# A change to a kernel

A Trainium2 kernel in raw Bass for eight cores. Each change is traced through the code before it is run; then its result is given, and at the end why.

## The inputs

The reference program's inputs, by name, type and shape, before any split over the cores:

~~~text
L0_attn_hidden_states: float32 [8, 2048, 1024]
L0_attn_Wq: float32 [256, 1024]
L0_attn_Wk: float32 [256, 1024]
L0_attn_Wv: float32 [1024, 1024]
L0_attn_Wo: float32 [1024, 1024]
L0_attn_g_weight: float32 [64]
L0_ffn_W1: float32 [4096, 1024]
L0_ffn_b1: float32 [4096]
L0_ffn_W2: float32 [1024, 4096]
L0_ffn_b2: float32 [1024]
~~~

## The kernel

This version passes the check below. Parts that the changes do not touch are left out, as marked.

~~~python
import contextlib
import math
import numpy as np
import concourse.bass as bass
import concourse.mybir as mybir
from concourse.bass_utils import run_bass_kernel_spmd
F32 = mybir.dt.float32
BF16 = mybir.dt.bfloat16
AF = mybir.ActivationFunctionType
ALU = mybir.AluOpType
AX = mybir.AxisListType.X
T = 2048
D = 1024
E = 64
FF = 4096
NT = 16
KD = 8
NI = 32
NJ = 32
SC = 1.0 / math.sqrt(32.0)
BI = 4.0 / math.sqrt(32.0)
KB = 1024
SBUF_BASE = 16512
EMPTIED_BY = {"q": "D", "k": "D", "qk": "D", "qg": "A", "qv": "AD", "s": "A",
              "vk": "AD", "v": "A", "kx": "A", "q2": "A", "vv": "A", "v1": "A", "t": "A",
              "wo": "D", "th": "D"}
TH_SLOT = 26
def ln_tile(i):
    return {0: 5, 1: 6, 2: 8, 3: 9}.get(i, i + 7 if i <= 8 else None)
LN_LATE = {0: 4, 2: 7, 4: 10}
def turned_first(i):
    t = ln_tile(i - 1) if i else None
    return () if t is None else (t,)
def turned_late(i):
    return (LN_LATE[i],) if i in LN_LATE else ()
def own_unit(n):
    if 16 <= n < 28:
        return ("kx", n)
    return ("v", n) if n % 16 == 15 else ("vk", n)
def side_unit(i):
    B, ph = i // 4, i % 4
    if i < 16:
        base = 16 + 4 * (B - 1)
        if B == 0:
            return (None, None, ("qk", 1), ("qg", 1))[ph]
        return (("vv", base), ("qk", B + 1), ("qv", B + 1), ("v1", base + 3))[ph]
    elif B < 7 and ph in (1, 2):
        return (("qk", "qg")[ph - 1], B + 1)
    return None
def side_value(B):
    return 16 + 4 * (B - 2) + 2
def value_unit(n):
    if not 16 <= n < 28:
        return own_unit(n)
    m, r = divmod(n - 16, 4)
    return (("vv", n), ("vv", n - 1), ("qv", m + 2), ("v1", n))[r]
def square_unit(B):
    return ("qv" if 2 <= B <= 4 else "qg", B)
N_FIRST = 17
N_SETUP = 26
# ... lines 61 to 79 left out
UNITS = unit_table()
UID = {u: n for n, u in enumerate(UNITS)}
A_DONE = []
D_DONE = []
# ... lines 84 to 86 left out
PAIR_NO = [(n - UID[("s", 31)]) % 2 for n in range(len(UNITS))]
# ... lines 88 to 91 left out
LAST_ON_PAIR = [max([m for m in range(n) if PAIR_NO[m] == PAIR_NO[n]], default=None)
                for n in range(len(UNITS))]
LOADS = [("a1", n) for n in range(16)] + [("t1", n) for n in range(12)]
# ... lines 95 to 97 left out
LID = {x: n for n, x in enumerate(LOADS)}
STG = [n % 2 for n in range(28)] + [None] * (len(LOADS) - 28)
# ... lines 100 to 103 left out
ORD = [STG[:n + 1].count(STG[n]) for n in range(len(LOADS))]
GP_Q = {3: 1, 6: 2, 10: 3, 14: 4, 18: 5, 22: 6, 26: 7}
GP_LOADS = {8: [0, 1], 25: [16], 26: [17], 30: [18]}
# ... lines 107 to 110 left out
T_PE = 4
# ... lines 112 to 114 left out
def updates(i):
    return i + 1 if i < 15 else i
NU = 16
NG = 2 * NU
PRODUCTS = ("P1", "P7", "P5", "P6", "P2", "P4", "P3")
def up_order():
    order = []
    for g in range(NG):
        for name in PRODUCTS:
            if name not in ("P7", "P4"):
                order.append((g, name))
            elif g >= 2:
                order.append((g - 1, name))
        if g == 0:
            order += [(0, "P7"), (0, "P4")]
    return order + [(NG - 1, "P7"), (NG - 1, "P4")]
UP_NO = {x: n + 1 for n, x in enumerate(up_order())}
DOWN_NO = {}
# ... lines 133 to 138 left out
OUT = []
# ... lines 140 to 145 left out
SUMMED = [n for n in range(8, 32) if OUT[n][0] in ("C22", "C12")]
SUM_NO = {n: k + 1 for k, n in enumerate(SUMMED)}
COPY_NO = {n: k + 1 for k, n in enumerate(n for n in range(32) if n not in SUM_NO)}
def out_no(q, name):
    return 4 * q + [x[0] for x in OUT[4 * q:4 * q + 4]].index(name)
LAST_OF = {"C11": "P2", "C22": "P7", "C12": "P3", "C21": "P4"}
ROW_SUM_AT = {21: "T1", 23: "T2", 25: "T4", 27: "T3"}
SIGN_AT = {20: 0, 22: 1, 24: 2, 26: 3, 28: 4, 29: 5, 30: 6, 31: 7}
def build_program():
    nc = bass.Bass("TRN2", target_bir_lowering=False)
    x_d = nc.dram_tensor("x", [T, D], F32, kind="ExternalInput").ap()
    wqk_d = nc.dram_tensor("wqk", [2, 128, KD, 256], F32, kind="ExternalInput").ap()
    wv_d = nc.dram_tensor("wv", [2, KD, 128, 512], F32, kind="ExternalInput").ap()
    wo_d = nc.dram_tensor("wo", [KD, 2, 128, 512], F32, kind="ExternalInput").ap()
    g_d = nc.dram_tensor("g128", [128, 1], F32, kind="ExternalInput").ap()
    w1_d = nc.dram_tensor("w1r", [16, 4, 128, 512], F32, kind="ExternalInput").ap()
    b1_d = nc.dram_tensor("b1r", [128, 32], F32, kind="ExternalInput").ap()
    w2_d = nc.dram_tensor("w2r", [16, 4, 128, 512], F32, kind="ExternalInput").ap()
    b2_d = nc.dram_tensor("b2r", [1, D], F32, kind="ExternalInput").ap()
    out_d = nc.dram_tensor("out", [T, D], F32, kind="ExternalOutput").ap()
    h_scr = nc.dram_tensor("h_scr", [NJ, 128, 4, 256], BF16, kind="Internal").ap()
    def at(name, shape, dt, off_kb):
        return nc.alloc_sbuf_tensor_at(name, shape, dt,
                                       offset=SBUF_BASE + int(off_kb * KB))
# ... lines 170 to 192 left out
    hS = {"S1": at("hS1", [128, 16, 128], BF16, 200),
          "S2": at("hS2", [128, 16, 128], BF16, 184),
          "S4": at("hS4", [128, 16, 128], BF16, 32)}
    ds5 = at("ds5", [128, 512], F32, 180)
    du2 = at("du2", [128, 512], F32, 182)
    ob = at("ob", [128, 6, 512], F32, 36)
    rst = at("rst", [128, 3, D], F32, 64)
    wqk = at("wqk_sb", [128, 2, KD, 256], BF16, 76)
    wv = at("wv_sb", [128, 2, KD, 512], BF16, 84)
    xr = at("xr", [128, 4, D], F32, 60)
    xn_tm = at("xn_tm", [128, 2, D], BF16, 200)
    ident = at("ident", [128, 128], BF16, 196.25)
    hio = at("hio", [128, 8], F32, 48.25)
    htmp = at("htmp", [128, 8], F32, 48.5)
    hmask = at("hmask", [128, 8], F32, 48.75)
    wo = at("wo_sb", [128, KD, D], BF16, 100)
    yT = at("yT", [128, NT, KD, 128], BF16, 116)
    qblk = at("qblk", [128, 2, 8, 512], BF16, 148)
    qkT = at("qkT", [128, 2, 2, 512], BF16, 164)
    vk = at("vk", [128, 2, 1024], BF16, 168)
    v2 = at("v2", [128, 12, 512], BF16, 48)
    kf0 = at("kf0", [128, 2, 8, 8, 16], BF16, 172)
    kf1 = at("kf1", [128, 2, 2, 128], BF16, 176)
    qf0 = at("qf0", [128, 2, 8, 128], BF16, 177)
    Am = at("Am", [128, 2, 8, 128], BF16, 181)
    qf1 = at("qf1", [128, 2, 2, 512], BF16, 185)
    st0 = at("st0", [128, 512], BF16, 189)
    st1 = at("st1", [128, 2, 256], BF16, 190)
    ysq = at("ysq", [128, 512], BF16, 191)
    ytm = at("ytm", [128, 2, 512], BF16, 192)
    L0 = at("L0", [128, 8, 8, 16], BF16, 194)
    L1 = at("L1", [128, 8, 8], BF16, 196)
    KX = at("KX", [128, 8, 64], BF16, 196.5)
    tril05 = at("tril05", [128, 128], BF16, 197.75)
    tio = at("tio", [128, 8, 16], F32, 198)
    Ix = at("Ix", [128, 8, 25], BF16, 198.5)
    Bh = at("Bh", [128, 8], F32, 199)
    mio = at("mio", [128, 2, 4], F32, 199.25)
    mtmp = at("mtmp", [128, 4], F32, 199.5)
    m1 = at("m1", [128, 2, 4], F32, 199.75)
    C_G, C_EPS, C_BI, C_Z, C_O, C_J = 0, 1, 2, 3, 4, 12
    C_S1, C_S2, C_TH, C_T1, C_T1N, C_T2, C_T2N = 5, 6, 7, 8, 9, 10, 11
    C_A1, C_A2 = 16, 32
    C_B1 = 48
    C_ST = 80
    C_MV = 104
    C_SD = 108
    C_RC = 110
    C_SS = 112
    C_SR = 128
    C_RI = 144
    C_ONES = 256
    def cc(col, n=1):
        return consts[:, col:col + n]
    nc.const_aps.register(F32, 0.0, cc(C_Z))
    nc.const_aps.register(F32, 1.0, cc(C_O))
    pSS = nc.alloc_psum_tensor("pSS", [128, 1024], F32)
    pST = nc.alloc_psum_tensor("pST", [128, 1024], F32)
    pY = nc.alloc_psum_tensor("pY", [128, 1024], F32)
    pW = nc.alloc_psum_tensor("pW", [128, 1024], F32)
    def set_of(g):
        return (pSS, pST) if g == 0 or g % 2 else (pW, pY)
    def set_before(g):
        return {0: None, 1: 0, 2: None}.get(g, g - 2)
    def up_bank(g, name):
        v, w = set_of(g)
        return {"C11": v[:, 0:512], "C12": v[:, 512:1024],
                "C21": w[:, 0:512], "C22": w[:, 512:1024]}[name]
    def down_bank(q, name):
        v, w = (pSS, pST) if q % 2 else (pW, pY)
        return {"C11": v[:, 0:512], "C12": v[:, 512:1024],
                "C21": w[:, 0:512], "C22": w[:, 512:1024]}[name]
    def h_part(q, u, par, half):
        return hP[u // 8][:, q % 4, 2 * (u % 8) + par, half, :]
    def h_parts(q, jh, par, half):
        return hP[jh][:, q % 4, par:16:2, half, :]
    def bank(key, half=0):
        t = (pSS, pW, pY)[PAIR_NO[UID[key]]]
        return t[:, 512 * half:512 * half + 512]
    def banks(key):
        return (pSS, pW, pY)[PAIR_NO[UID[key]]][:]
    ctx = contextlib.ExitStack()
    def S(name):
        return ctx.enter_context(nc.semaphore(name))
    class Ring:
        def __init__(self, name, k):
            self.s = [S(f"{name}{n}") for n in range(k)]
        def inc(self, dma, i):
            dma.then_inc(self.s[i % len(self.s)], 16)
        def wait_done(self, e, i):
            e.wait_ge(self.s[i % len(self.s)], 16 * (i // len(self.s) + 1))
    dC = S("dC"); dB2 = S("dB2"); dX = Ring("dX", 4); dA2 = Ring("dA2", 3)
    dQK = [S("dQK0"), S("dQK1")]; dV0 = [S("dV0a"), S("dV0b")]; dV1 = [S("dV1a"), S("dV1b")]; dWO = S("dWO")
    dQS = S("dQS"); dQP = S("dQP"); dQR = S("dQR"); dYT = Ring("dYT", 2); dXC = Ring("dXC", 4)
    dRS = Ring("dRS", 3); dO = Ring("dO", 6)
    dL = [S(f"dL{n}") for n in range(6)]
    sIO = S("sIO"); gMK = S("gMK"); sMS = S("sMS"); sSU = S("sSU")
    sLB = S("sLB"); sLA = S("sLA"); sLS = S("sLS"); sLR = S("sLR"); sXN = S("sXN")
    pWU = S("pWU"); pYD = S("pYD"); pU = S("pU")
    pTH = S("pTH"); pT = S("pT"); pP = S("pP"); pD = S("pD"); pDU = S("pDU")
    aT = S("aT"); aW = S("aW"); aYS = S("aYS"); aRS = S("aRS"); aS0 = S("aS0")
    sA1 = S("sA1"); sA1D = S("sA1D"); sA2 = [S("sA2a"), S("sA2d")]; sSG = S("sSG"); sRW = S("sRW"); aG = S("aG")
    aSD = S("aSD"); aS5 = S("aS5"); aU2 = S("aU2")
    aDS = S("aDS"); aE = S("aE"); aD5 = S("aD5"); aDU = S("aDU")
    dQM = S("dQM"); dW = S("dW"); dKF = S("dKF"); dRD = S("dRD"); dRC = S("dRC")
    dNM = S("dNM"); dS1 = S("dS1"); sTR = S("sTR"); sTH = S("sTH"); sTC = S("sTC")
    sWOG = S("sWOG"); sT1 = S("sT1"); sT2 = S("sT2"); sTA = S("sTA")
    dRB = S("dRB");  dOE = S("dOE");
    dC12 = S("dC12"); dC22 = S("dC22"); sTS = S("sTS")
    sWA = S("sWA"); sWS = S("sWS"); sTW = S("sTW"); sTWA = S("sTWA"); sHA = S("sHA")
    sH = {"S1": S("sH1"), "S2": S("sH2"), "S3": S("sH3"), "S4": S("sH4")}
    dHS = [S("dHS0"), S("dHS1")]; dHL = Ring("dHL", 8)
    def load_done(e, key):
        n = LID[key]
        e.wait_ge(dL[STG[n]], 16 * ORD[n])
    def unit_filled(e, key):
        e.wait_ge(pWU, UID[key] + 1)
    def unit_emptied(e, key):
        if "A" in EMPTIED_BY[key[0]]:
            e.wait_ge(aW, A_DONE[UID[key]])
        if "D" in EMPTIED_BY[key[0]]:
            e.wait_ge(dW, D_DONE[UID[key]])
    def bank_free(e, key):
        m = LAST_ON_PAIR[UID[key]]
        if m is not None:
            unit_emptied(e, UNITS[m])
    def q_ready(e, B):
        unit_emptied(e, ("qk" if B else "q", B))
    def k_ready(e, B):
        unit_emptied(e, ("qk" if B else "k", B))
    TURN = (pW, pSS, pST, pY)
    def product(e, g, name):
        e.wait_ge(pP, UP_NO[(g, name)])
    def down_product(e, q, name):
        e.wait_ge(pD, DOWN_NO[(q, name)])
    def bank_left(e, q, name):
        n = out_no(q, name)
        if n in COPY_NO:
            e.wait_ge(aE, COPY_NO[n])
        else:
            e.wait_ge(dOE, SUM_NO[n])
    def slot_free(e, n):
        if n >= 6:
            dO.wait_done(e, n - 6)
        else:
            e.wait_ge(sT2, 16)
    def turned(e, t):
        if t < T_PE:
            e.wait_ge(aT, t + 1)
        else:
            unit_emptied(e, ("t", t))
    Q_SHARE = 4
    def values(n):
        return v2[:, n - 16, :] if 16 <= n < 28 else vk[:, n % 2, 0:512]
    def q_block(e, B, heads, done):
        q_ready(e, B)
        for h in heads:
            e.dma_start(out=qblk[16 * h:16 * h + 16, B % 2, h, :],
                        in_=qkT[16 * h:16 * h + 16, B % 2, 0, :]).then_inc(done, 16)
    def sync_stream(e):
        def x_in(t):
            dX.inc(e.dma_start(out=xr[:, t % 4, :],
                               in_=x_d[t * 128:(t + 1) * 128, :]), t)
        def x_next(t):
            e.wait_ge(sXN, t + 1)
            if t == 0:
                e.wait_ge(dQK[0], 16)
            elif t <= 2:
                e.wait_ge(dV0[t - 1], 16)
            if t + 4 < NT:
                x_in(t + 4)
        for t in range(4):
            x_in(t)
        e.dma_start(out=cc(C_G), in_=g_d).then_inc(dC, 16)
        e.dma_start(out=consts[:, C_B1:C_B1 + 32], in_=b1_d).then_inc(dC, 16)
        def q_raw(B):
            q_ready(e, B)
            for g in range(2):
                e.dma_start(out=qf1[64:128, B % 2, g, :],
                            in_=qkT[64 * g:64 * g + 64, B % 2, 0, :]).then_inc(dQR, 16)
        def y_out(i):
            e.wait_ge(dNM, i + 1)
            if i >= 2:
                dYT.wait_done(e, i - 2)
            dYT.inc(e.dma_start(
                out=yT[:, i % 16, 4 * (i // 16):4 * (i // 16) + 4, :],
                in_=ytm[:, i % 2, :].rearrange("p (b i) -> p b i", b=4, i=128),
                transpose=True), i)
        def x_copy(t):
            dXC.inc(e.dma_start(out=out_d[t * 128:(t + 1) * 128, :],
                                in_=x_d[t * 128:(t + 1) * 128, :]), t)
        for t in range(3):
            x_next(t)
        e.wait_ge(sMS, 4)
        q_raw(0)
        for t in (3, 4):
            x_next(t)
        for i in range(NI):
            if i >= 1:
                y_out(i - 1)
            if i and i in LN_LATE:
                x_next(LN_LATE[i])
            if ln_tile(i) is not None:
                x_next(ln_tile(i))
            if side_unit(i) is not None and side_unit(i)[0] == "qk":
                q_block(e, i // 4 + 1, range(8 - Q_SHARE), dQS)
                q_raw(i // 4 + 1)
            if 5 <= i < 21:
                x_copy(i - 5)
        y_out(31)
        def a2_in(n):
            if n >= 3:
                e.wait_ge(sA2[(n - 3) % 2], (n - 3) // 2 + 1)
            else:
                unit_filled(e, ("wo", 31))
            dA2.inc(e.dma_start(
                out=stg2[n % 3][:].rearrange("p (m f) -> p m f", m=4, f=512),
                in_=w2_d[n].rearrange("m p f -> p m f")), n)
        for n in range(16):
            a2_in(n)
        for n in range(26, 32):
            dO.wait_done(e, n)
    def gp_stream(e):
        e.iota(tio[:].rearrange("p a b -> p (a b)"), [[1, 128]], base=0,
               channel_multiplier=-1,
               allow_small_or_imprecise_dtypes=True).then_inc(sIO, 1)
        e.iota(hio[:], [[-16, 8]], base=0, channel_multiplier=1,
               allow_small_or_imprecise_dtypes=True).then_inc(sIO, 1)
        e.iota(mio[:, 0, :], [[-8, 4]], base=0, channel_multiplier=1,
               allow_small_or_imprecise_dtypes=True).then_inc(sIO, 1)
        e.iota(mio[:, 1, :], [[-16, 4]], base=-64, channel_multiplier=1,
               allow_small_or_imprecise_dtypes=True).then_inc(sIO, 1)
        e.wait_ge(sSU, N_FIRST)
        e.memset(m1[:], 0.0).then_inc(sMS, 1)
        e.memset(kf1[:].rearrange("p a g t -> p (a g t)"), 1.0).then_inc(sMS, 1)
        e.memset(qf1[:].rearrange("p a g t -> p (a g t)"), 1.0).then_inc(sMS, 1)
        e.memset(qblk[:, 1, :, :].rearrange("p h t -> p (h t)").bitcast(F32),
                 0.0).then_inc(sMS, 1)
        for t in range(3):
            dX.wait_done(e, t)
        e.dma_start(out=wqk[:, 0, :, :], in_=wqk_d[0]).then_inc(dQK[0], 16)
        dX.wait_done(e, 3)
        for n in range(2):
            e.dma_start(out=wv[:, 0, 4 * n:4 * n + 4, :],
                        in_=wv_d[0, 4 * n:4 * n + 4].rearrange("k p f -> p k f")
                        ).then_inc(dV0[n], 16)
        def wo_in(n):
            e.dma_start(
                out=wo[:, 2 * n:2 * n + 2, :].rearrange("p k (h f) -> p (k h) f",
                                                        h=2, f=512),
                in_=wo_d[2 * n:2 * n + 2].rearrange("k h p f -> p (k h) f")
            ).then_inc(dWO, 16)
        def load(n):
            kind, u = LOADS[n]
            before = [m for m in range(n) if STG[m] == STG[n]]
            if before:
                was, wu = LOADS[before[-1]]
                if was == "a1" and wu in A1_DVE:
                    e.wait_ge(sA1D, A1_DVE.index(wu) + 1)
                elif was == "a1":
                    e.wait_ge(sA1, A1_ACT.index(wu) + 1)
                else:
                    e.wait_ge({"t1": sT1, "t2": sT2}[was], wu + 1)
            if kind == "t2" and u < 2:
                e.wait_ge(sA2[1], 7 + u)
            if kind == "t2" and u in (8, 9):
                product(e, NG - 1, "P4")
            src = w1_d[u] if kind in ("a1", "t1") else w2_d[u]
            e.dma_start(out=stg[STG[n]][:].rearrange("p (m f) -> p m f", m=4, f=512),
                        in_=src.rearrange("m p f -> p m f")).then_inc(dL[STG[n]], 16)
        def res_out(c):
            unit_emptied(e, ("wo", 16 + c))
            dXC.wait_done(e, c)
            dRS.inc(e.dma_start(out=out_d[c * 128:(c + 1) * 128, :],
                                in_=rst[:, c % 3, :], accum_op=ALU.add), c)
        for i in range(NI):
            am = Am[:, i % 2, :, :]
            unit_emptied(e, ("s", i))
            e.affine_select(am, am, [[0, 8], [1, 128]], ALU.is_ge, 0.0, base=0,
                            channel_multiplier=-1).then_inc(gMK, 1)
            if i < 2:
                e.dma_start(out=wv[:, 1, 4 * i:4 * i + 4, :],
                            in_=wv_d[1, 4 * i:4 * i + 4].rearrange("k p f -> p k f")
                            ).then_inc(dV1[i], 16)
            if i in GP_Q:
                q_block(e, GP_Q[i], range(8 - Q_SHARE, 8), dQP)
            if i in (4, 5, 6, 10):
                wo_in({4: 0, 5: 1, 6: 2, 10: 3}[i])
            if i == 7:
                e.dma_start(out=wqk[:, 1, :, :], in_=wqk_d[1]).then_inc(dQK[1], 16)
            if i == 10:
                e.dma_start(out=b2bc[:], in_=b2_d.broadcast_to([128, D])).then_inc(dB2, 16)
            if i >= 20:
                res_out(i - 20)
            for n in GP_LOADS.get(i, []):
                load(n)
        for c in (12, 13):
            res_out(c)
        load(19)
        for c in (14, 15):
            res_out(c)
        for n in range(20, len(LOADS)):
            load(n)
        for par in range(2):
            e.wait_ge(dHS[par], 16 * NU)
        def h_back(q):
            down_product(e, q, "C22" if q < 2 else "P4")
            for jh in range(2):
                dHL.inc(e.dma_start(
                    out=hP[jh][:, q, :, :, :].rearrange("p j h t -> p j (h t)"),
                    in_=h_scr[16 * jh:16 * jh + 16, :, q, :].rearrange(
                        "j p x -> p j x")), 2 * q + jh)
        def final_out(n):
            name, t, dh = OUT[n]
            bank_left(e, n // 4, name)
            dO.inc(e.dma_start(out=out_d[t * 128:(t + 1) * 128,
                                         dh * 512:(dh + 1) * 512],
                               in_=ob[:, n % 6, :], accum_op=ALU.add), n)
        for c in (13, 14, 15):
            dRS.wait_done(e, c)
        for n in range(32):
            final_out(n)
            if n in (3, 7, 11, 15):
                h_back(n // 4)
    def vec_stream(e):
        su = [0]
        def pub(ins):
            su[0] += 1
            ins.then_inc(sSU, 1)
        def fence():
            e.wait_ge(sSU, su[0])
        def ln_a(t):
            dX.wait_done(e, t)
            s6 = C_ST + 12 * (t % 2)
            e.bn_stats(cc(s6, 6), xr[:, t % 4, 0:512]).then_inc(sLB, 1)
            e.bn_stats(cc(s6 + 6, 6), xr[:, t % 4, 512:1024]).then_inc(sLB, 1)
            e.wait_ge(sLB, 2 * t + 2)
            e.bn_aggr(cc(C_MV + 2 * (t % 2), 2), cc(s6, 12)).then_inc(sLA, 1)
        def ln_b(t):
            e.wait_ge(sLS, t + 1)
            e.reciprocal(cc(C_RC + t % 2), cc(C_SD + t % 2)).then_inc(sLR, 1)
            if t >= T_PE + 2:
                unit_filled(e, ("t", t - 2))
            elif t >= 2:
                e.wait_ge(pT, t - 1)
            e.wait_ge(sLR, t + 1)
            e.tensor_scalar(xn_tm[:, t % 2, :], xr[:, t % 4, :],
                            cc(C_MV + 2 * (t % 2)), cc(C_RC + t % 2),
                            ALU.subtract, ALU.mult).then_inc(sXN, 1)
        pub(e.memset(cc(C_EPS), 1e-5))
        pub(e.memset(cc(C_BI), BI))
        pub(e.memset(cc(C_Z), 0.0))
        pub(e.memset(cc(C_O), 1.0))
        pub(e.memset(consts[:, C_ONES:C_ONES + 128], 1.0))
        e.wait_ge(sIO, 2)
        t2 = tio[:].rearrange("p a b -> p (a b)")
        pub(e.tensor_single_scalar(ident[:], t2, 0.0, ALU.is_equal))
        pub(e.tensor_single_scalar(Ix[:, :, 0:16], tio[:], 0.0, ALU.is_equal))
        pub(e.tensor_single_scalar(Ix[:, :, 16:25], tio[:, :, 0:9], 0.0,
                                   ALU.is_equal))
        pub(e.tensor_single_scalar(htmp[:], hio[:], 0.0, ALU.is_ge))
        fence()
        pub(e.scalar_tensor_tensor(hmask[:], hio[:], 15.0, htmp[:], ALU.is_le,
                                   ALU.mult))
        pub(e.tensor_reduce(Bh[:], Ix[:, :, 0:16], AX, ALU.add))
        pub(e.tensor_copy(L0[:, :, 0, :], Ix[:, :, 0:16]))
# ... lines 559 to 580 left out
        e.wait_ge(sIO, 4)
        e.wait_ge(sMS, 1)
        pub(e.tensor_scalar(mtmp[0:32], mio[0:32, 0, :], 0.0, 1.0 / 32, ALU.is_ge,
                            ALU.mult))
        pub(e.tensor_scalar(mtmp[32:64], mio[32:64, 0, :], 32.0, 1.0 / 32, ALU.is_ge,
                            ALU.mult))
        pub(e.tensor_scalar(mtmp[64:128], mio[64:128, 1, :], 0.0, 0.25, ALU.is_ge,
                            ALU.mult))
        fence()
        pub(e.scalar_tensor_tensor(m1[0:32, 0, :], mio[0:32, 0, :], 7.0, mtmp[0:32],
                                   ALU.is_le, ALU.mult))
        pub(e.scalar_tensor_tensor(m1[32:64, 1, :], mio[32:64, 0, :], 39.0,
                                   mtmp[32:64], ALU.is_le, ALU.mult))
        pub(e.scalar_tensor_tensor(
            m1[64:128, :, :], mio[64:128, 1, :].unsqueeze(1).broadcast_to([64, 2, 4]),
            15.0, mtmp[64:128].unsqueeze(1).broadcast_to([64, 2, 4]), ALU.is_le,
            ALU.mult))
        pub(e.memset(m1[32:33, 0, :], 1.0))
        pub(e.memset(m1[0:1, 1, :], 1.0))
        pub(e.tensor_scalar(tril05[:], t2, 0.0, 0.5, ALU.is_ge, ALU.mult))
        assert su[0] == N_SETUP
        def empty_first(kind, half):
            unit_filled(e, (kind, 0))
            e.tensor_copy(qkT[:, 0, half, :], bank((kind, 0))).then_inc(dW, 1)
        def empty_qk(B):
            unit_filled(e, ("qk", B))
            e.tensor_copy(qkT[:, B % 2, :, :].rearrange("p a t -> p (a t)"),
                          banks(("qk", B))).then_inc(dW, 1)
        def empty_kx(n):
            key = own_unit(n)
            if key[0] == "vk":
                unit_filled(e, key)
                e.tensor_copy(vk[:, n % 2, 512:1024], bank(key, 1)).then_inc(dW, 1)
        def empty_v(B):
            unit_filled(e, ("qv", B))
            e.tensor_copy(values(side_value(B)), bank(("qv", B), 1)).then_inc(dW, 1)
        def features_k(i):
            b = i % 2
            key = own_unit(i)
            if key[0] == "vk":
                e.wait_ge(dW, D_DONE[UID[key]])
            else:
                unit_emptied(e, key)
            kx = vk[:, b, 512:1024].rearrange("p (h f) -> p h f", h=8, f=64)
            k16 = kx[:, :, 0:16]
            p0 = list(k16.ap[0])
            e.tensor_tensor(kf0[:, b, :, 0, :], k16, kx[:, :, 48:64], ALU.mult)
            e.tensor_tensor(
                kf0[:, b, :, 2:8:2, :],
                bass.AP(k16.tensor, k16.offset, [p0, [64, 8], [0, 3], [1, 16]]),
                bass.AP(k16.tensor, k16.offset + 2, [p0, [64, 8], [2, 3], [1, 16]]),
                ALU.mult)
            e.tensor_tensor(
                kf0[:, b, :, 1:8:2, :],
                bass.AP(k16.tensor, k16.offset, [p0, [64, 8], [0, 4], [1, 16]]),
                bass.AP(k16.tensor, k16.offset + 24, [p0, [64, 8], [2, 4], [1, 16]]),
                ALU.mult)
            o1 = kf1[:, b, :, :]
            q1 = list(o1.ap[0])
            e.tensor_tensor(
                bass.AP(o1.tensor, o1.offset, [q1, [160, 2], [8, 4], [1, 8]]),
                bass.AP(k16.tensor, k16.offset, [p0, [256, 2], [64, 4], [1, 8]]),
                bass.AP(k16.tensor, k16.offset + 8, [p0, [256, 2], [64, 4], [1, 8]]),
                ALU.mult)
            e.tensor_copy(
                bass.AP(o1.tensor, o1.offset + 64, [q1, [128, 2], [16, 4], [1, 16]]),
                bass.AP(k16.tensor, k16.offset, [p0, [256, 2], [64, 4], [1, 16]])
            ).then_inc(dKF, 1)
        def rms_and_scale(i):
            b = i % 2
            e.wait_ge(aRS, i + 1)
            ri = cc(C_RI + 8 * b, 8)
            e.reciprocal(ri, cc(C_SR + 8 * b, 8)).then_inc(dRC, 1)
            if i >= 2:
                dYT.wait_done(e, i - 2)
            e.wait_ge(dRC, i + 1)
            e.tensor_tensor(
                ytm[:, b, :].rearrange("p (h f) -> p h f", h=8, f=E),
                pY[:, 512 * b:512 * b + 512].rearrange("p (h f) -> p h f", h=8, f=E),
                ri.unsqueeze(2).broadcast_to([128, 8, E]), ALU.mult).then_inc(dNM, 1)
        def square_sums(i):
            b = i % 2
            e.wait_ge(aYS, i + 1)
            e.tensor_reduce(cc(C_SS + 8 * b, 8),
                            ysq[:].rearrange("p (h f) -> p h f", h=8, f=E),
                            AX, ALU.add).then_inc(dRD, 1)
        def empty_wo(i):
            c = i - 16
            unit_filled(e, ("wo", i))
            if c >= 3:
                dRS.wait_done(e, c - 3)
            if c == 0:
                e.wait_ge(dB2, 16)
            e.tensor_tensor(rst[:, c % 3, :], banks(("wo", i)), b2bc[:],
                            ALU.add).then_inc(dW, 1)
        def abs_sum(key, col):
            load_done(e, key)
            e.tensor_reduce(cc(col), stg[STG[LID[key]]][:], AX, ALU.add,
                            apply_absolute_value=True).then_inc(sA1D, 1)
        def sum_part(i):
            if i in A1_SLOT and A1_SLOT.index(i) in A1_DVE:
                n = A1_SLOT.index(i)
                abs_sum(("a1", n), C_A1 + n)
        def abs_sum2(n):
            dA2.wait_done(e, n)
            e.tensor_reduce(cc(C_A2 + n), stg2[n % 3][:], AX, ALU.add,
                            apply_absolute_value=True).then_inc(sA2[1], 1)
        def threshold(src, n, col):
            e.tensor_scalar(cc(C_TH), src, 1.0 / (FF * D), 1e-8, ALU.mult,
                            ALU.max).then_inc(sTH, 1)
            e.wait_ge(sTH, n + 1)
            e.tensor_scalar(cc(col), cc(C_TH), 0.5, None, ALU.mult).then_inc(sTC, 1)
            e.tensor_scalar(cc(col + 1), cc(C_TH), -0.5, None,
                            ALU.mult).then_inc(sTC, 1)
            e.wait_ge(sTC, 2 * n + 2)
        tern = [0]
        def ternary(dst, key, col, done, part=slice(0, 2048)):
            load_done(e, key)
            src = stg[STG[LID[key]]][:, part]
            dst = dst[:, part]
            e.tensor_single_scalar(dst, src, cc(col + 1), ALU.is_lt).then_inc(sTA, 1)
            tern[0] += 1
            e.wait_ge(sTA, tern[0])
            last = e.scalar_tensor_tensor(dst, src, cc(col), dst, ALU.is_gt,
                                          ALU.subtract)
            if part.stop == 2048:
                last.then_inc(done, 1)
        def ternary1(u, part=slice(0, 2048)):
            if u == 1:
                unit_filled(e, own_unit(31))
            if u == 2:
                for c in (13, 14, 15):
                    dRS.wait_done(e, c)
            if u >= 3:
                product(e, 2 * (u - 3) + 1, "P4")
            ternary(w1c[u % 3][:, 0:4, :].rearrange("p m f -> p (m f)"),
                    ("t1", u), C_T1, sT1, part)
        def sums1(u):
            w = w1c[u % 3]
            e.wait_ge(sT1, u + 1)
            e.tensor_tensor(w[:, 4, :], w[:, 2, :], w[:, 3, :], ALU.add).then_inc(sWA, 1)
            e.wait_ge(sWA, 2 * u + 1)
            e.tensor_tensor(w[:, 5, :], w[:, 4, :], w[:, 0, :],
                            ALU.subtract).then_inc(sWA, 1)
            e.tensor_tensor(w[:, 2, :], w[:, 0, :], w[:, 2, :], ALU.subtract)
            e.wait_ge(sWA, 2 * u + 2)
            e.tensor_tensor(w[:, 6, :], w[:, 1, :], w[:, 5, :],
                            ALU.subtract).then_inc(sWS, 1)
        def ternary2(u):
            load_done(e, ("t2", u))
            e.wait_ge(sSG, u + 1)
            dst = wr[u][:].rearrange("p j f -> p (j f)")
            e.scalar_tensor_tensor(dst, stg[STG[LID[("t2", u)]]][:], cc(C_T2), dst,
                                   ALU.is_gt, ALU.min).then_inc(sT2, 1)
        def row_sum(name, p):
            a, b = slice(8 * p, 8 * p + 4), slice(8 * p + 4, 8 * p + 8)
            no = {"T1": 0, "T2": 1, "T4": 2, "T3": 3}[name] + 4 * p
            if no == 0:
                for t in range(16):
                    turned(e, t)
            elif no == 4:
                unit_filled(e, own_unit(31))
            else:
                e.wait_ge(sTS, no)
            if name == "T1":
                out, x, y = tx[("T1", p)][:], xnT[:, b, 0:4, :], xnT[:, a, 0:4, :]
            elif name == "T2":
                out, x, y = tx[("T2", p)][:], xnT[:, b, 4:8, :], tx[("T1", p)][:]
            elif name == "T4":
                out, x, y = tx[("T4", p)][:], xnT[:, a, 4:8, :], tx[("T2", p)][:]
            else:
                out, x, y = xnT[:, b, 0:4, :], xnT[:, b, 4:8, :], xnT[:, b, 0:4, :]
            e.tensor_tensor(out, x, y, ALU.subtract).then_inc(sTS, 1)
        def add12(g):
            product(e, g, "P3")
            e.wait_ge(aU2, g + 1)
            b = up_bank(g, "C12")
            e.tensor_tensor(b, b, u2[:, g % 2, :], ALU.add).then_inc(dC12, 1)
        def add22(g):
            product(e, g, "P7")
            e.wait_ge(aS5, g + 1)
            m = set_before(g)
            if m is not None:
                e.wait_ge(aG, 2 * m + 2)
            e.tensor_tensor(up_bank(g, "C22"), up_bank(g, "C21"), s5[:, g % 2, :],
                            ALU.add).then_inc(dC22, 1)
        empty_first("q", 0)
# ... lines 768 to 774 left out
        for i in range(NI):
            B = i // 4
# ... lines 777 to 860 left out
                e.wait_ge(sA2[0], 8)
                e.wait_ge(sA2[1], 8)
                e.tensor_reduce(cc(C_S2), cc(C_A2, 16), AX, ALU.add).then_inc(sTR, 1)
            if g == 19:
                e.wait_ge(pTH, 1)
                threshold(up_bank(19, "C22")[:, 0:1], 1, C_T2)
            if g in SIGN_AT:
                ternary2(SIGN_AT[g])
        add22(NG - 1)
        add12(NG - 1)
        def sums2(u, name):
            t1, t2, t4 = (tw[k][:, u, :] for k in ("T1", "T2", "T4"))
            w = wr[u]
            if name == "T1":
                e.wait_ge(sT2, u + 1)
                e.tensor_tensor(t1, w[:, 1, :], w[:, 0, :], ALU.subtract).then_inc(sTWA, 1)
            elif name == "T2":
                e.wait_ge(sTWA, u + 1)
                e.tensor_tensor(t2, w[:, 3, :], t1, ALU.subtract).then_inc(sTW, 1)
            elif name == "T3":
                if u == NU - 1:
                    down_product(e, 1, "C22")
                else:
                    e.wait_ge(pDU, u + 1)
                e.tensor_tensor(w[:, 1, :], w[:, 3, :], w[:, 1, :],
                                ALU.subtract).then_inc(sTW, 1)
            else:
                e.tensor_tensor(t4, w[:, 2, :], t2, ALU.subtract).then_inc(sTW, 1)
        hs = [0]
        def own_sum(ins):
            hs[0] += 1
            ins.then_inc(sHA, 1)
        def sums_h(q, name):
            if q >= 4:
                for jh in range(2):
                    dHL.wait_done(e, 2 * (q - 4) + jh)
            if q > 2:
                down_product(e, q - 1, {"S1": "P5", "S2": "P6", "S4": "P3",
                                        "S3": "P6"}[name])
            e.wait_ge(sHA, hs[0])
            for jh in range(2):
                a11, a12 = (h_parts(q, jh, par, 0) for par in range(2))
                a21, a22 = (h_parts(q, jh, par, 1) for par in range(2))
                s1, s2, s4 = (hS[k][:, 8 * jh:8 * jh + 8, :] for k in ("S1", "S2", "S4"))
                if name == "S1":
                    ins = e.tensor_tensor(s1, a21, a22, ALU.add)
                elif name == "S2":
                    ins = e.tensor_tensor(s2, s1, a11, ALU.subtract)
                elif name == "S3":
                    ins = e.tensor_tensor(a21, a11, a21, ALU.subtract)
                else:
                    ins = e.tensor_tensor(s4, a12, s2, ALU.subtract)
                own_sum(ins)
            e.wait_ge(sHA, hs[0])
            e.sem_inc(sH[name], 1)
        done = 0
        for u in range(len(SIGN_AT), NU):
            ternary2(u)
            while done < 2 * (u - 7):
                sums2(done, "T1")
                sums2(done, "T2")
                done += 1
        for name in ("S1", "S2", "S3", "S4"):
            sums_h(2, name)
        for u in range(NU):
            sums2(u, "T4")
        for u in range(NU):
            sums2(u, "T3")
        def sum_out(n):
            q = n // 4
            name = OUT[n][0]
            down_product(e, q, LAST_OF[name])
            slot_free(e, n)
            if name == "C22":
                e.wait_ge(aD5, q - 1)
                src, kept = down_bank(q, "C21"), ds5
            else:
                e.wait_ge(aDU, q - 1)
                src, kept = down_bank(q, "C12"), du2
            e.tensor_tensor(ob[:, n % 6, :], src, kept[:], ALU.add).then_inc(dOE, 1)
        for q in range(2, 8):
            for name in ("C22", "C12"):
                sum_out(out_no(q, name))
            if q + 1 < 8:
                for name in ("S1", "S2", "S3", "S4"):
                    sums_h(q + 1, name)
    def sca_stream(e):
        e.wait_ge(sSU, 4)
        e.activation(cc(C_J), cc(C_Z), AF.Sqrt)
        def ln_sqrt(t):
            e.wait_ge(sLA, t + 1)
            e.activation(cc(C_SD + t % 2), cc(C_MV + 2 * (t % 2) + 1), AF.Sqrt,
                         bias=cc(C_EPS)).then_inc(sLS, 1)
        def empty_own(n):
            key = own_unit(n)
            unit_filled(e, key)
            if key[0] in ("vk", "v"):
                ins = e.copy(vk[:, n % 2, 0:512], bank(key))
            else:
                ins = e.copy(vk[:, n % 2, 512:1024], bank(key))
            ins.then_inc(aW, 1)
        def empty_turned(t):
            unit_filled(e, ("t", t))
            e.copy(xnT[:, t, :, :].rearrange("p k f -> p (k f)"),
                   banks(("t", t))).then_inc(aW, 1)
        def features_q(n):
            unit_filled(e, ("q2", n))
            e.activation(qf0[:, n % 2, :, :].rearrange("p h f -> p (h f)"),
                         banks(("q2", n)), AF.Square).then_inc(aW, 1)
        def empty_side(key):
            kind, n = key
            unit_filled(e, key)
            if kind == "vv":
                ins = e.copy(v2[:, n - 16:n - 14, :].rearrange("p c f -> p (c f)"),
                             banks(key))
            elif kind == "v1":
                ins = e.copy(v2[:, n - 16, :], bank(key))
            else:
                e.activation(qf1[0:32, n % 2, 0, :], bank(key)[0:32, :], AF.Square)
                ins = e.activation(qf1[32:64, n % 2, 1, :], bank(key)[32:64, :],
                                   AF.Square)
            ins.then_inc(aW, 1)
        def rms_sqrt(i):
            e.wait_ge(dRD, i + 1)
            e.activation(cc(C_SR + 8 * (i % 2), 8), cc(C_SS + 8 * (i % 2), 8), AF.Sqrt,
                         scale=1.0 / E, bias=cc(C_EPS)).then_inc(aRS, 1)
        def abs_sum(key, col, done):
            load_done(e, key)
            buf = stg[STG[LID[key]]][:]
            e.activation(buf, buf, AF.Abs, accum_out=cc(col)).then_inc(done, 1)
        def sum_part(i):
            if i in A1_SLOT and A1_SLOT.index(i) in A1_ACT:
                n = A1_SLOT.index(i)
                abs_sum(("a1", n), C_A1 + n, sA1)
        def turn_out(t):
            e.wait_ge(pT, t + 1)
            e.copy(xnT[:, t, :, :].rearrange("p k f -> p (k f)"),
                   TURN[t][:]).then_inc(aT, 1)
        ln_sqrt(0)
        for t in range(1, 4):
            ln_sqrt(t)
            turn_out(t - 1)
        turn_out(3)
        e.wait_ge(sMS, 3)
        empty_side(("qg", 0))
        for i in range(NI):
            b = i % 2
            unit_filled(e, ("s", i))
            e.activation(Am[:, b, :, :].rearrange("p h f -> p (h f)"),
                         banks(("s", i)), AF.Square, bias=cc(C_BI),
                         scale=SC).then_inc(aW, 1)
            if i in LN_LATE:
                ln_sqrt(LN_LATE[i])
            if i == 0:
                empty_own(0)
            for t in turned_first(i):
                empty_turned(t)
            if 1 <= i < 19:
                rms_sqrt(i - 1)
            if i + 1 < NI:
                empty_own(i + 1)
            if ln_tile(i) is not None:
                ln_sqrt(ln_tile(i))
            if i % 16 < 15:
                e.wait_ge(pU, updates(i))
                e.mul(st0[:], pST[:, 0:512], 1.0 / 32).then_inc(aS0, 1)
            if i >= 19:
                rms_sqrt(i - 1)
            if (i + 1) % 16 and i + 1 < NI:
                features_q(i + 1)
            for t in turned_late(i):
                empty_turned(t)
            if i >= 19:
                sum_part(i)
            e.wait_ge(pYD, i + 1)
            e.activation(ysq[:], pY[:, 512 * b:512 * b + 512],
                         AF.Square).then_inc(aYS, 1)
            if i < 19:
                sum_part(i)
            if side_unit(i) is not None and side_unit(i)[0] != "qk":
                empty_side(side_unit(i))
        def seed(g):
            product(e, g, "P1")
            if g == 2:
                unit_emptied(e, ("wo", 30))
            elif g:
                e.wait_ge(aG, 2 * set_before(g) + 2)
            e.copy(up_bank(g, "C21"), up_bank(g, "C11")).then_inc(aSD, 1)
        def keep5(g):
            product(e, g, "P5")
            if g >= 2:
                e.wait_ge(dC22, g - 1)
            e.copy(s5[:, g % 2, :], up_bank(g, "C12")).then_inc(aS5, 1)
        def keep_u2(g):
            product(e, g, "P6")
            if g >= 2:
                e.wait_ge(dC12, g - 1)
            e.copy(u2[:, g % 2, :], up_bank(g, "C21")).then_inc(aU2, 1)
# ... lines 1059 to 1075 left out
        def abs_sum2(n):
            dA2.wait_done(e, n)
            buf = stg2[n % 3][:]
            e.activation(buf, buf, AF.Abs, accum_out=cc(C_A2 + n)).then_inc(sA2[0], 1)
# ... lines 1080 to 1100 left out
        def spill(g, par):
            if g % 2:
                e.wait_ge(aG, 2 * g + 1 + par)
                e.dma_start(out=h_scr[g - 1 + par].rearrange("p k x -> p (k x)"),
                            in_=hst[:, par, :]).then_inc(dHS[par], 16)
        def copy_out(n):
            q = n // 4
            name = OUT[n][0]
            down_product(e, q, name if q < 2 else LAST_OF[name])
            slot_free(e, n)
            e.copy(ob[:, n % 6, :], down_bank(q, name)).then_inc(aE, 1)
# ... lines 1112 to 1159 left out
    def ten_stream(e):
        def proj_q_or_k(dst, B, o):
            hf, t0 = B // 4, 4 * (B % 4)
            for kd in range(KD):
                mm = e.matmul(dst, wqk[:, hf, kd, o:o + 128],
                              xnT[:, t0:t0 + 4, kd, :],
                              start=(kd == 0), stop=(kd == KD - 1))
            return mm
        def proj_v(dst, n):
            hf, c = n // 16, n % 16
            for sem in (dV0, dV1)[hf]:
                e.wait_ge(sem, 16)
            turned(e, c)
            for kd in range(KD):
                mm = e.matmul(dst, xnT[:, c, kd, :], wv[:, hf, kd, :],
                              start=(kd == 0), stop=(kd == KD - 1))
            return mm
# ... lines 1177 to 1189 left out
        def spread_q(n):
            key = ("q2", n)
            B, c4 = n // 4, n % 4
            bank_free(e, key)
            q_ready(e, B)
            for h in range(8):
                mm = e.matmul(banks(key)[:, 128 * h:128 * h + 128],
                              L0[:, h, :, :].rearrange("p o i -> p (o i)"),
                              qkT[:, B % 2, 0, 128 * c4:128 * c4 + 128],
                              start=True, stop=True)
            mm.then_inc(pWU, 1)
        def turn(dst, t):
            e.wait_ge(sXN, t + 1)
            for kd in range(KD):
                mm = e.matmul(dst[:, 128 * kd:128 * kd + 128],
                              xn_tm[:, t % 2, 128 * kd:128 * kd + 128], ident[:],
                              start=True, stop=True)
            return mm
        def turn_unit(t):
            bank_free(e, ("t", t))
            turn(banks(("t", t)), t).then_inc(pWU, 1)
        def first(kind, o):
            key = (kind, 0)
            if kind == "q":
                e.wait_ge(dQK[0], 16)
                for t in range(4):
                    turned(e, t)
            proj_q_or_k(bank(key), 0, o).then_inc(pWU, 1)
# ... lines 1218 to 1239 left out
        def scores(i):
# ... lines 1241 to 1243 left out
            if c4 == 0:
                if B == 0:
                    e.wait_ge(dQM, 8)
                else:
                    e.wait_ge(dQS, 16 * (8 - Q_SHARE) * B)
                    e.wait_ge(dQP, 16 * Q_SHARE * B)
                k_ready(e, B)
            for n in range(2):
# ... lines 1252 to 1257 left out
        def y_before(i):
# ... lines 1259 to 1268 left out
            if c4 == 0 or i % 16 == 1:
                unit_emptied(e, square_unit(B))
                e.wait_ge(dQR, 32 * (B + 1))
            e.wait_ge(aS0, updates(i - 1))
            e.wait_ge(dS1, updates(i - 1))
# ... lines 1274 to 1282 left out
        def y_within(i):
            b = i % 2
            yb = pY[:, 512 * b:512 * b + 512]
            e.wait_ge(gMK, i + 1)
            for h in range(8):
                mm = e.matmul(yb[:, E * h:E * h + E], Am[:, b, h, :],
                              values(i)[:, E * h:E * h + E], start=False, stop=True,
                              skip_group_check=True)
            mm.then_inc(pYD, 1)
# ... lines 1292 to 1306 left out
        def proj_out(i):
# ... lines 1308 to 1311 left out
            else:
                bank_free(e, key)
            dYT.wait_done(e, i)
            e.wait_ge(sWOG, KD)
            for dh in range(2):
# ... lines 1317 to 1496 left out
def kernel(L0_attn_hidden_states, L0_attn_Wq, L0_attn_Wk, L0_attn_Wv,
           L0_attn_Wo, L0_attn_g_weight, L0_ffn_W1, L0_ffn_b1, L0_ffn_W2,
           L0_ffn_b2):
    def f32(a):
        return np.asarray(a, dtype=np.float32)
    def packed(a):
        return np.ascontiguousarray(a)
# ... lines 1504 to 1509 left out
    g128 = packed(np.tile(f32(L0_attn_g_weight), 2).reshape(128, 1))
# ... lines 1511 to 1526 left out
~~~

## The check

Each version is built for the chip and then run in the instruction-level simulator with its race detector on. The run must end, and the outputs must be finite and agree with the reference within bounds. A version can fail by a data race, a semaphore race, a deadlock, NaN or inf, wrong values, a read of memory that it has not written, or a refusal by the build. The simulator fills memory that was never written with NaN and refuses most reads of bytes that still belong to an earlier tile.

## Change 1, to the kernel above

~~~diff
--- before.py
+++ after.py
@@ -283,7 +283,7 @@
             e.wait_ge(self.s[i % len(self.s)], 16 * (i // len(self.s) + 1))
     dC = S("dC"); dB2 = S("dB2"); dX = Ring("dX", 4); dA2 = Ring("dA2", 3)
     dQK = [S("dQK0"), S("dQK1")]; dV0 = [S("dV0a"), S("dV0b")]; dV1 = [S("dV1a"), S("dV1b")]; dWO = S("dWO")
-    dQS = S("dQS"); dQP = S("dQP"); dQR = S("dQR"); dYT = Ring("dYT", 2); dXC = Ring("dXC", 4)
+    dQS = S("dQS"); dQP = S("dQP"); dQR = S("dQR"); dYT = Ring("dYT", 2); dXC = Ring("dXC", 4); dXE = Ring("dXE", 4)
     dRS = Ring("dRS", 3); dO = Ring("dO", 6)
     dL = [S(f"dL{n}") for n in range(6)]
     sIO = S("sIO"); gMK = S("gMK"); sMS = S("sMS"); sSU = S("sSU")
@@ -360,6 +360,8 @@
             elif t <= 2:
                 e.wait_ge(dV0[t - 1], 16)
             if t + 4 < NT:
+                if t >= 4:
+                    dXC.wait_done(e, t - 4)
                 x_in(t + 4)
         for t in range(4):
             x_in(t)
@@ -379,7 +381,7 @@
                 in_=ytm[:, i % 2, :].rearrange("p (b i) -> p b i", b=4, i=128),
                 transpose=True), i)
         def x_copy(t):
-            dXC.inc(e.dma_start(out=out_d[t * 128:(t + 1) * 128, :],
+            dXE.inc(e.dma_start(out=out_d[t * 128:(t + 1) * 128, :],
                                 in_=x_d[t * 128:(t + 1) * 128, :]), t)
         for t in range(3):
             x_next(t)
@@ -397,8 +399,8 @@
             if side_unit(i) is not None and side_unit(i)[0] == "qk":
                 q_block(e, i // 4 + 1, range(8 - Q_SHARE), dQS)
                 q_raw(i // 4 + 1)
-            if 5 <= i < 21:
-                x_copy(i - 5)
+            if 10 <= i < 18 and i % 2 == 0:
+                x_copy((i - 10) // 2)
         y_out(31)
         def a2_in(n):
             if n >= 3:
@@ -462,7 +464,10 @@
                         in_=src.rearrange("m p f -> p m f")).then_inc(dL[STG[n]], 16)
         def res_out(c):
             unit_emptied(e, ("wo", 16 + c))
-            dXC.wait_done(e, c)
+            if c < 4:
+                dXE.wait_done(e, c)
+            else:
+                dXC.wait_done(e, c - 4)
             dRS.inc(e.dma_start(out=out_d[c * 128:(c + 1) * 128, :],
                                 in_=rst[:, c % 3, :], accum_op=ALU.add), c)
         for i in range(NI):
@@ -951,6 +956,9 @@
             e.wait_ge(sLA, t + 1)
             e.activation(cc(C_SD + t % 2), cc(C_MV + 2 * (t % 2) + 1), AF.Sqrt,
                          bias=cc(C_EPS)).then_inc(sLS, 1)
+            if t >= 4:
+                dXC.inc(e.dma_start(out=out_d[t * 128:(t + 1) * 128, :],
+                                    in_=xr[:, t % 4, :]), t - 4)
         def empty_own(n):
             key = own_unit(n)
             unit_filled(e, key)
~~~

### Trace

1. The hunks in order.
- Semaphores: a new ring `dXE` of 4 beside `dXC` of 4.
- `x_next(t)`: for `t >= 4` with `t + 4 < NT`, a new `dXC.wait_done(e, t - 4)` before `x_in(t + 4)` refills `xr[:, t % 4, :]`.
- `x_copy`: the DRAM-to-DRAM copy of x rows into `out_d` now increments `dXE`.
- Sync loop: `x_copy` runs at i = 10, 12, 14, 16 for t = 0..3, instead of i = 5..20 for t = 0..15.
- `res_out(c)`: c < 4 waits on `dXE` c, otherwise on `dXC` c - 4.
- `ln_sqrt(t)` on ScalarE: for t >= 4, a DMA from `xr[:, t % 4, :]` to the rows of `out_d`, incrementing `dXC` with index t - 4.

2. Semaphore budget. `Ring("dXE", 4)` adds four. Counting the printed declarations gives about 114 before and 118 after, against 256 per core. The space is there.

3. Is the new DMA legal, and are its bytes there? It copies [128, 1024] fp32 from SBUF to [128, 1024] fp32 in DRAM, with no cast, no accumulate and no transpose. The Trainium skill's DMA page lets ScalarE issue plain DMAs through the hardware generator. `ln_sqrt(t)` opens with `e.wait_ge(sLA, t + 1)`. VectorE raises `sLA` in `ln_a(t)`, after `dX.wait_done(e, t)` and both `bn_stats`. For t = 4, that means `dX` has slot 0 at 32, so the second load into `xr[:, 0]` has landed. Tile 15 works alike, with slot 3 at 64. The read is ordered after its writer.

4. Can `x_in` overwrite a slot while the new DMA reads it? First trip: `x_next(4)` waits for `sXN` 5, then `dXC` index 0, which is semaphore 0 at 16, and only then loads tile 8 into slot 0. Tile 4's copy has then landed. Middle: `x_next(8)` waits for index 4, semaphore 0 at 32, before loading tile 12. Last: `x_next(11)` waits for index 7, semaphore 3 at 32, before loading tile 15. For t = 12..15 the test `t + 4 < NT` is false, so neither a wait nor a load follows. Tiles 0..3 have no copy out of SBUF, so skipping the wait for t < 4 is right. Against `x_in` every refill is protected. Indices 8..11, the copies of tiles 12..15, get no wait here.

5. Can two DMAs in flight share one `dXC` semaphore? Index k + 4 belongs to tile t + 4. Its read needs the load of that tile, which `x_next(t)` issued only after index k was complete. For k = 4 and 8: tile 12 is loaded after index 4 is complete, so increments 33..48 of semaphore 0 come after 32 was reached. The order of issue also fits: ScalarE calls `ln_sqrt(4)` at i = 0 through `LN_LATE`, then 5; i = 1 gives 6; i = 2 gives 7 then 8; i = 3 gives 9; i = 4 gives 10 then 11; i = 5..8 give 12..15. `dXE` is used once per semaphore. No ambiguous count results.

6. Does the new wait close a cycle? `x_next(4)` runs before the sync loop. It needs `sXN` 5, for which `ln_sqrt(4)` must already have run, and the DMA is the next ScalarE instruction after that activation. The DMA has no wait of its own. The same holds at t = 11, issued in ScalarE's iteration 4. Beyond the `sXN` wait that was already there, sync needs only a completion of something already about to be issued. No cycle appears.

7. Is `out_d` ordered for the accumulating DMAs? `res_out(0)` to `res_out(3)` wait for `dXE` 0..3, issued by sync at i = 10..16. `res_out(4)` waits for `dXC` index 0, and `res_out(15)` for index 11, semaphore 3 at 48. Rows of tile t carry exactly one base copy, from `x_copy` for t < 4 and from `ln_sqrt` for t >= 4. Each row's accumulate therefore starts on a landed base.

8. Who else writes the bytes of `xr`? `xr` is `[128, 4, 1024]` fp32 at 60 KB, so its slots are 60–64, 64–68, 68–72 and 72–76 KB. `rst = at("rst", [128, 3, D], F32, 64)` covers 64–76 KB. Thus `rst` slot 0 is `xr` slot 1 (last tile 13), `rst` slot 1 is `xr` slot 2 (tile 14), and `rst` slot 2 is `xr` slot 3 (tile 15). `v2` is 12 KB from 48 to 60, `ob` is 36 to 48, and `wqk` starts at 76, so none of these overlap. Other buffers placed in the omitted allocation lines cannot be judged.

9. Does the first write to `rst` wait for the new reads? The writer is VectorE's `empty_wo(i)`, c = i - 16:
`unit_filled(e, ("wo", i))`, `dRS.wait_done(e, c - 3)` for c >= 3, `e.wait_ge(dB2, 16)` for c = 0, then `e.tensor_tensor(rst[:, c % 3, :], ...)`.
For c = 0 the write hits 64–68 KB, where the DMA of tile 13 (`dXC` index 9) reads. Of its waits, `pWU` comes from TensorE, and `dB2` from the load of b2 on GpSimd. Neither names `dXC`. c = 1 and c = 2 meet the copies of tiles 14 and 15 (indices 10 and 11) in the same way. Previously the only reader of `xr` after its load was VectorE itself, in `ln_a` and `ln_b`, on the same queue as the writer; the DMA is a new reader on another path.

10. Could another chain carry completion of indices 9..11 to VectorE before c = 0? The printed waits on `dXC` are the one in `x_next`, reaching index 7, and the one in `res_out`, reaching index 9 only at c = 13, long after c = 0. `res_out(0)` waits on `dXE`, and `dRS` for c = 3 inherits only that. Sync's `y_out` and `dYT` chain from `y_out(8)` on follows `x_next(15)`, which ends at `sXN`. ScalarE's later increments, `aW` or `aRS`, show that the DMA was issued, not that it finished: the skill's DMA page says a DMA's ordering is its completion semaphore at the full increment, and the issuing engine's progress is no substitute. The body of `proj_out` and part of VectorE's loop are left out; no wait for the new use of `dXC` is printed there, and no hunk adds one.

11. The gap in time is large: the DMA issues at i = 7 on ScalarE for tile 14, while `empty_wo` belongs to units 16 onward. Values would thus probably be right. A detector that asks for an ordering still finds a read of 64–68 KB by a DMA and a write by VectorE with nothing between them.

12. Weighing. Refills of `xr`, counts, accumulates and progress all hold. The fault is the tail: tiles 13, 14 and 15 are copied out of slots that `rst` reuses, and the only waits for those copies are in `res_out(13..15)`, after `rst` has been rewritten several times. This missing order is present on every schedule; wrong values would need a very late DMA. The forecast is a data race on SBUF between ScalarE's DMA read of `xr` and VectorE's first writes of `rst`.

Verdict before the run: it fails with a data race (chance of passing: 8 in 100).

### Result

The version failed with a data race.

~~~text
RaceCondition: Single-core race (core 0)
WRITE(rst_94) without proper synchronization with prior op READ(xr_97) that updates dXC1 to 48, but this WRITE only waited on dXC1 >= 32. The prior op is SDMA packets on HWDGE queue of Activation (qActDynamicHW) engines 0,1,2,3,4,5,6,7,8,9,10,11,12,13,14,15 (#9 on engine 0).
Prior Instruction I-7107 : ACT DMACopy out=[dt.float32@out_set+1703936:[[1024, 128], [1, 1024]]] in=[dt.float32@xr_97_set+1024:[[4096, 128], [1, 1024]]] queue=qActDynamicHW mode=Copy oob_is_err=True cce_op=AluOpType.bypass single_packet=False ant_dge_precooked=True  update:S[dXC1]+=16
Current Instruction I-5854 : DVE TensorTensor out=[dt.float32@rst_94_set:[[3072, 128], [1, 1024]]] in=[dt.float32@pSS_set:[[1024, 128], [1, 1024]], dt.bfloat16@b2bc_51_set:[[1024, 128], [1, 1024]]] op=AluOpType.add  update:S[dW]++1
~~~

## Trying a fix

Steps 8 to 10 found it: the message's write is `empty_wo(16)` on `rst` slot 0; its read is tile 13's copy, `dXC` index 9, which needs `dXC1` at 48, not 32. VectorE needs indices 9 to 11 before reusing these slots; index 8 closes the last `xr` slot.

~~~diff
--- before.py
+++ after.py
@@ -677,4 +677,6 @@
             if c == 0:
                 e.wait_ge(dB2, 16)
+                for k in range(8, 12):
+                    dXC.wait_done(e, k)
             e.tensor_tensor(rst[:, c % 3, :], banks(("wo", i)), b2bc[:],
                             ALU.add).then_inc(dW, 1)
~~~

At c = 0 VectorE waits for each `dXC` semaphore at 48, its final count, so every copy out of `xr` has landed before any `rst` write. ScalarE issues these copies by i = 8 without a further wait, so no cycle is added. No new semaphore or space is needed. The remaining risk is a left-out buffer that reuses `xr` slot 0 before c = 0, or another fault hidden by the first message. Chance of passing: 88 in 100.

The patched version passed the check.

The run confirms that the added waits remove the race in the simulator; the patched version was not run on a chip. The patch cures the fault and keeps the whole change. It orders more than the printed lines need: indices 10 and 11 could wait until c = 1 and c = 2, and no printed buffer reuses `xr` slot 0, so index 8 guards only against a left-out one. No run tested it alone.

## Why change 1 failed

The rule that decides the case: an engine's write to bytes that an earlier DMA reads must be ordered after that DMA's read is complete, for instance by a wait for its full completion count, its own or through a chain of waits. It follows from the Trainium skill's DMA page. Before the change, `ln_a` and `ln_b` read `xr` on VectorE, the engine that writes `rst`, and the base copies read `x_d`. No printed wait orders the pair on a chip either, so a late DMA would put wrong rows into `out_d`.

The trace in hindsight. The forecast of a data race was right, and step 9 decided it. Step 10 rested partly on left-out VectorE lines and `proj_out`; the message settles that doubt, since it shows no sufficient wait. The message does not name the pairs of step 9 at c = 1 and c = 2; the added waits cover them too. The passing run of the patched version also bears out, for the simulator, steps 4 to 7 on refills, shared counts, progress and the accumulates.

To carry over. When a DMA becomes a new reader of an SBUF buffer, look for every later tensor placed on the same bytes by offset, not only for refills of that buffer. Check that the first write to each is ordered after the DMA's full count, directly or through other waits, the last round of slots included.
